# Ordering the ScalarE and VectorE reads of the projection banks T0 and T1 in `zproj`

A Trainium2 kernel in raw Bass, reviewed for correctness before it was run.

## The reference

~~~python
import numpy as np
import jax
import jax.numpy as jnp
def _softmax(x, axis=-1):
    return jax.nn.softmax(x, axis=axis)
def _gelu(x):
    return jax.nn.gelu(x, approximate=True)
def _silu(x):
    return jax.nn.silu(x)
def _sigmoid(x):
    return jax.nn.sigmoid(x)
def _layernorm(x, axis=-1, eps=1e-05):
    m = jnp.mean(x, axis=axis, keepdims=True)
    v = jnp.var(x, axis=axis, keepdims=True)
    return (x - m) / jnp.sqrt(v + eps)
def _scatter_add(tgt, idx, src, axis=0):
    return tgt.at[idx].add(src)
def _segment_sum(src, seg, n):
    return jax.ops.segment_sum(src, seg, n)
kernel_name = 'mk_sandwich_d1_jaxref_r4_3d54b5'
def setup_inputs(seed: int=0):
    np.random.seed(seed)
    _w = jnp.asarray
    def _L0_attn_setup():
        import jax, jax.numpy as jnp
        import numpy as np
        D_M = 256
        D_K = 256
        D_V = 256
        key = jax.random.key(seed)
        k1, k2, k3 = jax.random.split(key, 3)
        t = jax.random.normal(k1, (4, 512, D_M), dtype=jnp.float32)
        W_qkv = jax.random.normal(k2, (2 * D_K + D_V, D_M), dtype=jnp.float32) * (1.0 / np.sqrt(D_M))
        b_qkv = jax.random.normal(k3, (2 * D_K + D_V,), dtype=jnp.float32) * 0.01
        return {'t': t, 'W_qkv': W_qkv, 'b_qkv': b_qkv}
    _L0_attn_in = _L0_attn_setup()
    def _L0_ffn_setup():
        import jax, jax.numpy as jnp
        import numpy as np
        DIM = 256
        HIDDEN = 768
        SCALE = 1.0 / 127.0
        def _dequant(w_int, dtype):
            return w_int.astype(dtype) * jnp.asarray(SCALE, dtype)
        key = jax.random.key(seed)
        k_x, k_g, k_u, k_d = jax.random.split(key, 4)
        x = jax.random.normal(k_x, (4, 512, DIM), dtype=jnp.float32)
        w_gate = jax.random.randint(k_g, (HIDDEN, DIM), -127, 128, dtype=jnp.int32)
        w_up = jax.random.randint(k_u, (HIDDEN, DIM), -127, 128, dtype=jnp.int32)
        w_down = jax.random.randint(k_d, (DIM, HIDDEN), -127, 128, dtype=jnp.int32)
        return {'x': x, 'w_gate': w_gate, 'w_up': w_up, 'w_down': w_down}
    _L0_ffn_in = _L0_ffn_setup()
    _d = {'L0_attn_t': _L0_attn_in['t'], 'L0_attn_W_qkv': _L0_attn_in['W_qkv'], 'L0_attn_b_qkv': _L0_attn_in['b_qkv'], 'L0_ffn_w_gate': _L0_ffn_in['w_gate'], 'L0_ffn_w_up': _L0_ffn_in['w_up'], 'L0_ffn_w_down': _L0_ffn_in['w_down']}
    _x0 = _d['L0_attn_t']
    _d['L0_attn_t'] = jax.random.normal(jax.random.fold_in(jax.random.key(seed), 1), (16, 1024, 256), dtype=_x0.dtype)
    del _x0
    return _d
def reference(L0_attn_t, L0_attn_W_qkv, L0_attn_b_qkv, L0_ffn_w_gate, L0_ffn_w_up, L0_ffn_w_down):
    def _L0_attn_ref(t, W_qkv, b_qkv):
        import jax, jax.numpy as jnp
        import numpy as np
        D_M = 256
        D_K = 256
        D_V = 256
        qkv = jnp.einsum('bnd,ed->bne', t, W_qkv) + b_qkv
        Q = qkv[:, :, :D_K]
        K = qkv[:, :, D_K:2 * D_K]
        V = qkv[:, :, 2 * D_K:]
        scores = jnp.einsum('bqd,bkd->bqk', Q, K) / jnp.sqrt(jnp.float32(D_K)).astype(Q.dtype)
        attn = jax.nn.softmax(scores, axis=-1)
        return jnp.einsum('bqk,bkv->bqv', attn, V)
    def _L0_ffn_ref(x, w_gate, w_up, w_down):
        import jax, jax.numpy as jnp
        import numpy as np
        DIM = 256
        HIDDEN = 768
        SCALE = 1.0 / 127.0
        def _dequant(w_int, dtype):
            return w_int.astype(dtype) * jnp.asarray(SCALE, dtype)
        wg = _dequant(w_gate, x.dtype)
        wu = _dequant(w_up, x.dtype)
        wd = _dequant(w_down, x.dtype)
        gate = jnp.einsum('bsd,hd->bsh', x, wg)
        up = jnp.einsum('bsd,hd->bsh', x, wu)
        h = jax.nn.silu(gate) * up
        return jnp.einsum('bsh,dh->bsd', h, wd)
    x = L0_attn_t
    x = x + _layernorm(_L0_attn_ref(_layernorm(x, axis=-1), L0_attn_W_qkv, L0_attn_b_qkv), axis=-1)
    x = x + _layernorm(_L0_ffn_ref(_layernorm(x, axis=-1), L0_ffn_w_gate, L0_ffn_w_up, L0_ffn_w_down), axis=-1)
    return x
_drawn_inputs = setup_inputs
def setup_inputs(seed=0):
    import zlib
    import numpy as np
    out = dict(_drawn_inputs(seed))
    spreads = {}
    factors = {}
    for name, (base, spread) in spreads.items():
        noise = np.random.default_rng([zlib.crc32(name.encode()), seed]).standard_normal(out[name].shape)
        drawn = base * np.exp(spread * noise) if base else spread * noise
        out[name] = jnp.asarray(drawn.astype(out[name].dtype))
    for name, factor in factors.items():
        out[name] = (out[name] * factor).astype(out[name].dtype)
    return out
~~~

## The kernel before

This version failed with a data race:

~~~text
PsumBankConflict: PSUM bank conflict (core 0): DVE READ(T0) and the earlier Activation READ(T0) both use PSUM bank 4, partitions 0-31, and nothing orders them: the earlier instruction is Activation instruction #8 and engine DVE is only synchronized with Activation instructions through #7. Two engines may not access one 2048-byte PSUM bank within the same 32-partition quadrant at the same time, reads included and whether or not their bytes overlap (here partitions 0-127 on Activation and 0-127 on DVE): the bank is one single-ported RAM per partition and the hardware does not arbitrate. On trn2 the NEFF runs to completion and NRT reports TRAINIUM_NC_ERROR_TYPE_PSUM_COLLISION (NRT_EXEC_COMPLETED_WITH_ERR, code 1004), a colliding read can return corrupted data and a colliding Activation or DVE write is mostly dropped; measured for every pairing of a PE write, an Activation read or write and a DVE read or write in one block, clean across quadrants and across banks. Order the two with a semaphore wait, or put them on different banks. (neuron-cc's scheduler fences such pairs, in a pass concourse does not run; Tile serializes the accesses to each PSUM bank.)
Prior Instruction I-2134 : ACT Activation wait:S[v_w]>=18 out=[dt.float16@zTh_set:[[2048, 128], [1, 512]]] in=[dt.float32@T0_set:[[512, 128], [1, 512]], dt.float32@cb_set:[[2, 128], [1, 1]], 0.00000095367431640625, 0] func=ActivationFunctionType.Identity  update:S[a_hi]++1
[cut]
~~~

~~~python
import concourse.bass as bass
from concourse import mybir
from contextlib import ExitStack
import math
B, N, D, F = 16, 1024, 256, 768
NT = N // 128
NC = F // 128
EPS = 1e-5
SCALE = 1.0 / 127.0
XS = 2.0 ** 11
LNP = 15.0 * math.log(2.0)
OS = 2.0 ** -25
ZS = 2.0 ** -20
class Queues:
    def __init__(self):
        self.ops = {e: [] for e in ("pe", "act", "dve", "pool", "sp")}
        self.count = {}
    def put(self, engine, fn, waits=(), sig=None, step=1):
        got = None
        if sig is not None:
            self.count[sig] = self.count.get(sig, 0) + step
            got = (sig, self.count[sig])
        self.ops[engine].append((fn, [w for w in waits if w is not None], sig, step))
        return got
    def play(self, engine, handle, sems, part, seen, *args):
        for fn, waits, sig, step in part:
            for name, value in waits:
                if seen.get(name, 0) < value:
                    handle.wait_ge(sems[name], value)
                    seen[name] = value
            inst = fn(handle, *args)
            if sig is not None:
                inst.then_inc(sems[sig], step)
def sandwich(nc, x_d, wqkv_d, b_d, wg_d, wu_d, wd_d, out_d):
    f32 = mybir.dt.float32
    f16 = mybir.dt.float16
    i32 = mybir.dt.int32
    ALU = mybir.AluOpType
    ACT = mybir.ActivationFunctionType
    AX = mybir.AxisListType
    ctx = ExitStack()
    with ctx:
        def sb(name, shape, dt=f32):
            return ctx.enter_context(nc.sbuf_tensor(name, shape, dt))
        def pb(name, shape):
            return ctx.enter_context(nc.psum_tensor(name, shape, f32))
        X = [sb(f"X{i}", [128, NT, D]) for i in range(2)]
        xh, xl = sb("xh", [128, NT, D], f16), sb("xl", [128, NT, D], f16)
        xTh, xTl = sb("xTh", [128, 2, N], f16), sb("xTl", [128, 2, N], f16)
        zTh, zTl = sb("zTh", [128, 2, N], f16), sb("zTl", [128, 2, N], f16)
        P = sb("P", [128, 3, N])
        PTh, PTl = sb("PTh", [128, NT, 512], f16), sb("PTl", [128, NT, 512], f16)
        oTh, oTl = sb("oTh", [128, 2, 512], f16), sb("oTl", [128, 2, 512], f16)
        yTh, yTl = sb("yTh", [128, 2, 512], f16), sb("yTl", [128, 2, 512], f16)
        xn = sb("xn", [128, NT, D])
        yt = sb("yt", [128, 4, D])
        yn = sb("yn", [128, 4, D])
        hf = sb("hf", [128, 3, 512])
        gs = sb("gs", [128, NC, D])
        ft = sb("ft", [128, 4, D])
        Ah, Al = sb("Ah", [128, 2, D], f16), sb("Al", [128, 2, D], f16)
        Vh, Vl = sb("Vh", [128, 2, D], f16), sb("Vl", [128, 2, D], f16)
        Gh, Gl = sb("Gh", [128, 2, F], f16), sb("Gl", [128, 2, F], f16)
        Uh, Ul = sb("Uh", [128, 2, F], f16), sb("Ul", [128, 2, F], f16)
        Wh, Wl = sb("Wh", [128, NC, D], f16), sb("Wl", [128, NC, D], f16)
        cb = sb("cb", [128, 2])
        bq = sb("bq", [128, 2])
        b1 = sb("b1", [1, 3 * D])
        bvb = sb("bvb", [128, D])
        one1 = sb("one1", [1, 128])
        ones = sb("ones", [128, 1])
        mhalf = sb("mhalf", [128, NT])
        ident = sb("ident", [128, 128])
        fl = sb("fl", [128, 8])
        flag = sb("flag", [1, 1], i32)
        am = sb("am", [128, 6])
        ax = sb("ax", [1, 6])
        pw = sb("pw", [1, 16])
        sc1 = sb("sc1", [128, 6])
        sc2 = sb("sc2", [128, 6])
        zw = sb("zw", [128, 2, 512])
        mxs = sb("mxs", [128, 4])
        st1, mv1, rs1 = sb("st1", [128, NT, 6]), sb("mv1", [128, NT, 2]), sb("rs1", [128, NT])
        st2, mv2, rs2 = sb("st2", [128, 4, 6]), sb("mv2", [128, 4, 2]), sb("rs2", [128, 4])
        st3, mv3, rs3 = sb("st3", [128, 4, 6]), sb("mv3", [128, 4, 2]), sb("rs3", [128, 4])
        st4, mv4, rs4 = sb("st4", [128, 4, 6]), sb("mv4", [128, 4, 2]), sb("rs4", [128, 4])
        nmx = sb("nmx", [128, 4])
        rsum = sb("rsum", [128, 8])
        rinv = sb("rinv", [128, 8])
        SB = [pb("S0", [128, 1024]), pb("S1", [128, 1024])]
        TB = [pb("T0", [128, 512]), pb("T1", [128, 512])]
        OB = [pb("O0", [128, 512]), pb("O1", [128, 512])]
        q = Queues()
        put = q.put
        sfree = [(), ()]
        tfree = [(), ()]
        ofree = [(), ()]
        tturn = [0]
        def tbank():
            i = tturn[0] % 2
            tturn[0] += 1
            return i
        def split(src, hi, lo, ready, after=(), scale=None):
            if scale is None:
                h = put("act", lambda e: e.activation(hi, src, ACT.Copy), [ready, *after], "a_hi")
                l = put("dve", lambda e: e.tensor_tensor(out=lo, in0=src, in1=hi, op=ALU.subtract),
                        [ready, h, *after], "v_lo")
            else:
                h = put("act", lambda e: e.activation(hi, src, ACT.Copy, scale=scale), [ready, *after], "a_hi")
                l = put("dve", lambda e: e.scalar_tensor_tensor(out=lo, in0=src, scalar=scale, in1=hi,
                                                               op0=ALU.mult, op1=ALU.subtract),
                        [ready, h, *after], "v_lo")
            return h, l
        def mm3(pe, out, pairs, start=True, stop=True):
            terms = []
            for sh, sl, mh, ml in pairs:
                terms += [(sh, mh), (sh, ml), (sl, mh)]
            for i, (s, m) in enumerate(terms):
                last = pe.matmul(out, s, m, start=(start and i == 0), stop=(stop and i == len(terms) - 1))
            return last
        wq_s = X[1][:, 0:6, :]
        stage = [gs[:, 0:4, :], gs[:, 4:6, :], ft[:, :, :], hf[:, 0, :].rearrange("p (c d) -> p c d", d=D)]
        d_t = [yt[:, 0:3, :].rearrange("p a b -> p (a b)"), yn[:, 0:3, :].rearrange("p a b -> p (a b)")]
        l_w = put("act", lambda e: e.dma_start(wq_s, wqkv_d.rearrange("(c p) d -> p c d", p=128)), (), "d_wqkv", 16)
        l_b = put("act", lambda e: e.dma_start(b1[:, :], b_d.rearrange("(a n) -> a n", a=1)), (), "d_bias", 16)
        loads = {}
        def load_x(b, after=()):
            loads[b] = put("sp", lambda e: e.dma_start(X[b % 2][:, :, :], x_d[b, :, :].rearrange("(p t) d -> p t d", t=NT)),
                           after, f"d_x{b % 2}", 16)
        halves = [put("sp", lambda e, h=h: e.dma_start(
            X[0][:, 4 * h:4 * h + 4, :], x_d[0, :, :].rearrange("(p t) d -> p t d", t=NT)[:, 4 * h:4 * h + 4, :]), (), f"d_x0{'ab'[h]}", 16)
            for h in range(2)]
        for w, (dram, name) in enumerate(((wg_d, "d_g"), (wu_d, "d_u"))):
            for n, (c0, c1) in enumerate(((0, 4), (4, 6))):
                l = put("sp", lambda e, w=w, n=n, c0=c0, c1=c1, dram=dram: e.dma_start(
                    stage[2 * w + n].bitcast(i32), dram[c0 * 128:c1 * 128, :].rearrange("(c p) d -> p c d", p=128)), (), name, 16)
            if w == 0:
                l_g = l
        l_u = l
        for i in range(2):
            l_d = put("sp", lambda e, i=i: e.dma_start(d_t[i].bitcast(i32), wd_d[i * 128:(i + 1) * 128, :]), (), "d_d", 16)
        c_id = put("pool", lambda e: e.memset(ident[:, :], 0.0), (), "p_const")
        c_id = put("pool", lambda e: e.affine_select(out=ident[:, :], in_=ident[:, :], compare_op=ALU.not_equal,
                                                     fill=1.0, base=0, pattern=[[-1, 128]], channel_multiplier=1),
                   [c_id], "p_const")
        c_on = put("pool", lambda e: e.memset(ones[:, :], 1.0), (), "p_const")
        c_on = put("pool", lambda e: e.memset(one1[:, :], 1.0), (), "p_const")
        c_on = put("pool", lambda e: e.memset(mhalf[:, :], -0.5), (), "p_const")
        last = {}
        def norm_stats(srcs, st, mv, ts, waits, after):
            got = [put("dve", lambda e, s=s, t=t: e.bn_stats(st[:, t, :], s), w, "v_st") for s, t, w in zip(srcs, ts, waits)]
            for t, a, w in zip(ts, got, after):
                m = put("dve", lambda e, t=t: e.bn_aggr(mv[:, t, :], st[:, t, :]), [a, w], "v_mv")
            return m
        def inv_std(rs, mv, eps, waits, sig, mul=None):
            a = put("pool", lambda e: e.tensor_scalar(rs, mv, scalar1=eps, scalar2=mul, op0=ALU.add,
                                                      **({} if mul is None else {"op1": ALU.mult})), waits, sig)
            return put("pool", lambda e: e.tensor_tensor(out=rs, in0=rs, in1=mhalf[:, 0:rs.shape[1]], op=ALU.pow),
                       [a, c_on], sig)
        def stats1(b, parts=((0, NT),)):
            X_ = X[b % 2]
            for t0, t1 in parts:
                ready = halves[t0 // 4] if b == 0 else loads[b]
                m = norm_stats([X_[:, t, :] for t in range(t0, t1)], st1, mv1, range(t0, t1), [[ready]] * NT,
                               [last.get(f"xn{t}") for t in range(t0, t1)])
                r = inv_std(rs1[:, t0:t1], mv1[:, t0:t1, 1], EPS, [m], "p_rs1", XS ** -2)
                for t in range(t0, t1):
                    last[f"rs1_{t}"] = r
        def xnorm(b):
            X_ = X[b % 2]
            for t in range(NT):
                last[f"xn{t}"] = put("dve", lambda e, t=t: e.tensor_scalar(
                    xn[:, t, :], X_[:, t, :], scalar1=mv1[:, t, 0:1], scalar2=rs1[:, t:t + 1],
                    op0=ALU.subtract, op1=ALU.mult), [last[f"rs1_{t}"], last.get(f"xl{t}"), last.get("xT_pe")], "v_xn")
            last["xnorm_of"] = {**last.get("xnorm_of", {}), b: last[f"xn{NT - 1}"]}
        stats1(0, ((0, 4), (4, 8)))
        xnorm(0)
        pa = SB[0].rearrange("p (a n) -> p a n", a=2)[:, :, 0:D]
        for di in range(2):
            m_A = put("pe", lambda e, di=di, **_: [
                e.matmul(pa[:, di, :], wq_s[:, c, di * 128:(di + 1) * 128], wq_s[:, 2 + c, :],
                         start=(c == 0), stop=(c == 1)) for c in range(2)][-1], [l_w], "t_w")
        pb_, pc_ = OB[0], OB[1]
        for c in range(2):
            m = put("pe", lambda e, c=c, **_: e.matmul(pb_[:, c:c + 1], b1[0:1, c * 128:(c + 1) * 128], one1[0:1, 0:1],
                                                  start=True, stop=True), [l_b, c_on], "t_w")
        v0 = put("dve", lambda e: e.tensor_copy(bq[:, :], pb_[:, 0:2]), [m], "v_w")
        for dj in range(2):
            m = put("pe", lambda e, dj=dj, **_: [
                e.matmul(pc_[:, dj:dj + 1], wq_s[:, 2 + c, dj * 128:(dj + 1) * 128], bq[:, c:c + 1],
                         start=(c == 0), stop=(c == 1)) for c in range(2)][-1], [l_w, v0], "t_w")
        m_b = put("pe", lambda e, **_: e.matmul(pc_[:, 256:512], one1[0:1, :], b1[0:1, 2 * D:3 * D], start=True, stop=True),
                [c_on], "t_w")
        def abs_max(n, src, waits, factor=1.0):
            m = put("dve", lambda e: e.tensor_reduce(am[:, n:n + 1], src, axis=AX.XY if len(src.shape) == 3 else AX.X,
                                                     op=ALU.max, apply_absolute_value=True), waits, "v_w")
            if factor != 1.0:
                m = put("dve", lambda e: e.tensor_scalar(am[:, n:n + 1], am[:, n:n + 1], scalar1=factor, scalar2=None,
                                                         op0=ALU.mult), [m], "v_w")
            return m
        def powers(c0, c1, bank, free, ready, floor):
            n = c1 - c0
            m = put("pe", lambda e, **_: [e.matmul(bank[0:1, (c - c0) * 128:(c - c0 + 1) * 128], am[:, c:c + 1], ident[:, :],
                                                   start=True, stop=True) for c in range(c0, c1)][-1],
                    [ready, c_id, *free], "t_w")
            v = put("dve", lambda e: e.tensor_reduce(
                ax[0:1, c0:c1], bank[0:1, 0:n * 128].rearrange("p (a n) -> p a n", n=128), axis=AX.X, op=ALU.max), [m], "v_w")
            v = put("dve", lambda e: e.tensor_scalar(ax[0:1, c0:c1], ax[0:1, c0:c1], scalar1=floor, scalar2=None,
                                                     op0=ALU.max), [v], "v_w")
            up, down_ = pw[0:1, 2 * c0:2 * c0 + n], pw[0:1, 2 * c0 + n:2 * c0 + 2 * n]
            v = put("dve", lambda e: e.tensor_scalar(up.bitcast(i32), ax[0:1, c0:c1].bitcast(i32),
                                                     scalar1=0x7F800000, scalar2=None, op0=ALU.bitwise_and), [v], "v_w")
            v = put("dve", lambda e: e.reciprocal(down_, up), [v], "v_w")
            m = put("pe", lambda e, **_: e.matmul(bank[:, 384:384 + 2 * n], one1[0:1, :], pw[0:1, 2 * c0:2 * c0 + 2 * n],
                                                  start=True, stop=True), [v, c_on], "t_w")
            return m, [bank[:, 384 + i:385 + i] for i in range(2 * n)]
        def scaled(dst, src, k, waits):
            return put("dve", lambda e: e.tensor_scalar(dst, src, scalar1=k, scalar2=None, op0=ALU.mult), waits, "v_w")
        abs_max(1, wq_s[:, 4:6, :], [l_w])
        x0 = abs_max(0, pa, [m_A])
        x1 = abs_max(5, pc_[:, 0:2], [m_b], 2.0 ** -10)
        x1 = put("dve", lambda e: e.tensor_tensor(out=am[:, 0:1], in0=am[:, 0:1], in1=am[:, 5:6], op=ALU.max), [x0, x1], "v_w")
        m, (pA, pV, iA, iV) = powers(0, 2, pb_, (v0,), x1, 2.0 ** -100)
        sA, sC, sS, sV, eps2, iV_ = (sc1[:, n:n + 1] for n in range(6))
        for dst, src, k in ((sA, iA, 2.0 ** 14), (sC, iA, 2.0 ** 5), (sS, pA, 2.0 ** -20), (sV, iV, 2.0 ** 14),
                            (iV_, iV, 1.0), (eps2, iV, EPS ** 0.5)):
            s1_ok = scaled(dst, src, k, [m])
        s2_ok = put("dve", lambda e: e.tensor_tensor(out=eps2, in0=eps2, in1=eps2, op=ALU.mult), [s1_ok], "v_w")
        A_ok = sfree[0] = split(pa, Ah[:, :, :], Al[:, :, :], s1_ok, scale=sA)
        bias_ok = scaled(cb[:, :], pc_[:, 0:2], sC, [s1_ok])
        v2 = scaled(bvb[:, :], pc_[:, 256:512], iV_, [s1_ok])
        ofree[0], ofree[1] = (s1_ok,), (v2,)
        def transposed(blocks, out_h, out_l, ready, after=(), bank=None, scale=None):
            if bank is None:
                k = tbank()
                ps, free = TB[k], tfree[k]
            else:
                k, ps, free = None, *bank
            n = len(blocks)
            m = put("pe", lambda e, **_: [
                e.transpose(ps[:, j * 128:(j + 1) * 128], blk, ident[:, :]) for j, blk in enumerate(blocks)][-1],
                    [*ready, *free], "t_tr")
            src = ps[:, 0:n * 128]
            if len(out_h.shape) == 3:
                src = src.rearrange("p (a b) -> p a b", a=out_h.shape[1])
            h, l = split(src, out_h, out_l, m, after, scale)
            if bank is None:
                tfree[k] = (h, l)
            return m, (h, l)
        V_ok = []
        def value_weights():
            for di in range(2):
                _, ok = transposed([wq_s[:, 4 + c, di * 128:(di + 1) * 128] for c in range(2)],
                                   Vh[:, di, :], Vl[:, di, :], [l_w, c_id, s1_ok], scale=sV)
            V_ok.extend(ok)
        def xsplit(b, ts):
            for t in ts:
                h = put("act", lambda e, t=t: e.activation(xh[:, t, :], xn[:, t, :], ACT.Copy),
                        [last[f"xn{t}"], last.get("PV")], "a_xh")
                last[f"xl{t}"] = put("pool", lambda e, t=t: e.tensor_tensor(
                    out=xl[:, t, :], in0=xn[:, t, :], in1=xh[:, t, :], op=ALU.subtract), [h, last.get("PV")], "p_xl")
            last["xhat"] = last[f"xl{ts[-1]}"]
        def xtrans(b, t, bank=None):
            last["xT_pe"], last[f"xT{t // 4}"] = transposed(
                [xn[:, t + j, d * 128:(d + 1) * 128] for d in range(2) for j in range(2)],
                xTh[:, :, t * 128:(t + 2) * 128], xTl[:, :, t * 128:(t + 2) * 128],
                [last[f"xn{t + 1}"], c_id], [last.get("S")], bank)
        def zproj(b, g):
            for dj in range(2):
                k = tbank()
                m = put("pe", lambda e, k=k, dj=dj, **_: mm3(e, TB[k][:, :], [
                    (Ah[:, di, dj * 128:(dj + 1) * 128], Al[:, di, dj * 128:(dj + 1) * 128],
                     xTh[:, di, g * 512:(g + 1) * 512], xTl[:, di, g * 512:(g + 1) * 512]) for di in range(2)]),
                        [*A_ok, *last[f"xT{g}"], *tfree[k]], "t_z")
                hi, lo = zTh[:, dj, g * 512:(g + 1) * 512], zTl[:, dj, g * 512:(g + 1) * 512]
                h = put("act", lambda e, k=k, dj=dj, hi=hi: e.activation(hi, TB[k][:, :], ACT.Identity, bias=cb[:, dj:dj + 1],
                                                                        scale=ZS), [m, bias_ok, last.get("S")], "a_hi")
                w = put("dve", lambda e, k=k, dj=dj: e.tensor_scalar(zw[:, dj, :], TB[k][:, :], scalar1=ZS, scalar2=cb[:, dj:dj + 1],
                                                                   op0=ALU.mult, op1=ALU.add), [m, bias_ok, last.get(f"zw{dj}")], "v_zw")
                l = put("pool", lambda e, dj=dj, hi=hi, lo=lo: e.tensor_tensor(out=lo, in0=zw[:, dj, :], in1=hi, op=ALU.subtract),
                        [w, h, last.get("S")], "p_zl")
                last[f"zw{dj}"] = l
                tfree[k] = (h, w)
            last[f"z{g}"] = (h, l)
        def scores(b, g, t):
            i = (4 * g + t)
            k, col = i % 2, i * 128
            m = None
            for half in range(2):
                m = put("pe", lambda e, half=half, **_: mm3(e, SB[k][:, half * 512:(half + 1) * 512], [
                    (zTh[:, dj, col:col + 128], zTl[:, dj, col:col + 128],
                     xTh[:, dj, half * 512:(half + 1) * 512], xTl[:, dj, half * 512:(half + 1) * 512]) for dj in range(2)]),
                        [*last[f"z{g}"], *last[f"xT{half}"], *sfree[k]], "t_S")
            last["S"] = m
            c = i % 4
            x = put("dve", lambda e: e.tensor_reduce(mxs[:, c:c + 1], SB[k][:, :], axis=AX.X, op=ALU.max, negate=True),
                    [m], "v_max")
            x = put("dve", lambda e: e.tensor_scalar(nmx[:, c:c + 1], mxs[:, c:c + 1], scalar1=sS, scalar2=LNP,
                                                     op0=ALU.mult, op1=ALU.add), [x, last.get(f"exp{c}")], "v_max")
            last[f"max{i}"] = x
            last[f"Sm{i}"] = m
        def expo(b, g, t):
            i = 4 * g + t
            k, c, pbuf = i % 2, i % 4, i % 3
            e_ = put("act", lambda e: e.activation(P[:, pbuf, :], SB[k][:, :], ACT.Exp, bias=nmx[:, c:c + 1], scale=sS,
                                                  accum_out=rsum[:, i:i + 1]),
                     [last[f"max{i}"], last.get(f"PT{pbuf}"), last.get("wprep"), last.get(f"rinv{g}")], "a_exp")
            sfree[k] = (e_,)
            last[f"exp{c}"] = e_
            last[f"e{i}"] = e_
        def ptrans(b, g, t):
            i = 4 * g + t
            pbuf = i % 3
            for half in range(2):
                m, ok = transposed([P[:, pbuf, (4 * half + j) * 128:(4 * half + j + 1) * 128] for j in range(4)],
                                   PTh[:, 4 * half:4 * half + 4, t * 128:(t + 1) * 128],
                                   PTl[:, 4 * half:4 * half + 4, t * 128:(t + 1) * 128],
                                   [last[f"e{i}"]], [last.get("PV"), last.get("DN")])
                last[f"PTok{half}"] = ok
            last[f"PT{pbuf}"] = m
        def pv(b, g, between=None):
            last[f"rinv{g}"] = put("dve", lambda e: e.reciprocal(rinv[:, 4 * g:4 * g + 4], rsum[:, 4 * g:4 * g + 4]),
                                   [last[f"e{4 * g + 3}"], last.get(f"Y{g}")], "v_rinv")
            for dh in range(2):
                for q0 in range(0, NT, 4):
                    if between:
                        between(2 * dh + q0 // 4)
                    m = put("pe", lambda e, dh=dh, q0=q0, **_: mm3(e, OB[dh][:, :], [
                        (xh[:, kt, dh * 128:(dh + 1) * 128], xl[:, kt, dh * 128:(dh + 1) * 128],
                         PTh[:, kt, :], PTl[:, kt, :]) for kt in range(q0, q0 + 4)], q0 == 0, q0 == 4),
                            [*last[f"PTok{q0 // 4}"], last["xhat"], *ofree[dh]], "t_PV")
                last[f"PVm{dh}"] = m
            last["PV"] = m
        def pv_out(b, g, dhs=(0, 1)):
            for dh in dhs:
                h, l = split(OB[dh][:, :], oTh[:, dh, :], oTl[:, dh, :], last[f"PVm{dh}"], [last.get("Yp")], OS)
                ofree[dh] = (h, l)
                last["oT"] = (h, l)
        def ymm(b, g, ts, banks, between=None):
            todo = []
            for t0 in ts[::2]:
                pair = []
                for t in (t0, t0 + 1):
                    if t == 3 and between:
                        between()
                    out, free, setfree = banks(t)
                    m = put("pe", lambda e, t=t, out=out, **_: mm3(e, out, [
                        (oTh[:, dh, t * 128:(t + 1) * 128], oTl[:, dh, t * 128:(t + 1) * 128],
                         Vh[:, dh, :], Vl[:, dh, :]) for dh in range(2)]),
                            [*last["oT"], *V_ok, *free], "t_Y")
                    pair.append((t, out))
                last["Yp"] = m
                todo.append((m, pair, setfree))
            last["Ytodo"] = todo
        def after_y(b, g):
            X_ = X[b % 2]
            for m, pair, setfree in last["Ytodo"]:
                ys = []
                for t, out in pair:
                    i = 4 * g + t
                    ys.append(put("dve", lambda e, t=t, i=i, out=out: e.scalar_tensor_tensor(
                        out=yt[:, t, :], in0=out, scalar=rinv[:, i:i + 1], in1=bvb[:, :], op0=ALU.mult, op1=ALU.add),
                            [m, last[f"rinv{g}"], last.get(f"yadd{t}"), last.get("wprep"), bias_ok], "v_y"))
                last[f"Y{g}"] = ys[-1]
                setfree(ys[-1])
                ts = [t for t, _ in pair]
                mv = norm_stats([yt[:, t, :] for t in ts], st2, mv2, ts, [[y] for y in ys], [last.get(f"yadd{t}") for t in ts])
                yield
            r = inv_std(rs2[:, :], mv2[:, :, 1], eps2, [mv, s2_ok], "p_rs2")
            yield
            for t in range(4):
                i = 4 * g + t
                n = put("dve", lambda e, t=t: e.tensor_scalar(
                    yt[:, t, :], yt[:, t, :], scalar1=mv2[:, t, 0:1], scalar2=rs2[:, t:t + 1],
                    op0=ALU.subtract, op1=ALU.mult), [r], "v_yn")
                last[f"yadd{t}"] = put("pool", lambda e, t=t, i=i: e.tensor_tensor(
                    out=X_[:, i, :], in0=X_[:, i, :], in1=yt[:, t, :], op=ALU.add),
                    [n, last["xnorm_of"][b]], "p_x2")
                if t == 1:
                    yield
            yield
            for t0 in (0, 2):
                ts = (t0, t0 + 1)
                mv = norm_stats([X_[:, 4 * g + t, :] for t in ts], st3, mv3, ts, [[last[f"yadd{t}"]] for t in ts],
                                [last.get(f"yn{t}") for t in ts])
                yield
            r = inv_std(rs3[:, :], mv3[:, :, 1], EPS, [mv], "p_rs3", XS ** -2)
            yield
            for t in range(4):
                i = 4 * g + t
                last[f"yn{t}"] = put("dve", lambda e, t=t, i=i: e.tensor_scalar(
                    yn[:, t, :], X_[:, i, :], scalar1=mv3[:, t, 0:1], scalar2=rs3[:, t:t + 1],
                    op0=ALU.subtract, op1=ALU.mult), [r, last.get(f"ynT{t}")], "v_yn2")
                if t == 1:
                    yield
        def ytrans(b, g, banks=(None, None)):
            for t in (1, 3):
                m, ok = transposed(
                    [yn[:, t - 1, 0:128], yn[:, t, 0:128], yn[:, t - 1, 128:256], yn[:, t, 128:256]],
                    yTh[:, :, (t - 1) * 128:(t + 1) * 128], yTl[:, :, (t - 1) * 128:(t + 1) * 128],
                    [last[f"yn{t}"]], [last.get("GU")], banks[t // 2])
                last[f"ynT{t}"] = last[f"ynT{t - 1}"] = m
            last["yT"] = ok
        def passes(e, out, terms, start=True, stop=True):
            for i, (s_, m_) in enumerate(terms):
                last_ = e.matmul(out, s_, m_, start=(start and i == 0), stop=(stop and i == len(terms) - 1))
            return last_
        def gate_up(b, g, c):
            k, r = c % 2, c % 3
            for n, (wh, wl) in enumerate(((Gh, Gl), (Uh, Ul))):
                cs = slice(c * 128, (c + 1) * 128)
                m = put("pe", lambda e, three, n=n, wh=wh, wl=wl: passes(
                    e, SB[k][:, n * 512:(n + 1) * 512],
                    [(wh[:, di, cs], yTh[:, di, :]) for di in range(2)] +
                    [(wl[:, di, cs], yTh[:, di, :]) for di in range(2) if three], stop=False),
                        [last["yT"][0], *sfree[k]], "t_GU")
                m = put("pe", lambda e, three, n=n, wh=wh: passes(
                    e, SB[k][:, n * 512:(n + 1) * 512], [(wh[:, di, cs], yTl[:, di, :]) for di in range(2)], start=False),
                        [last["yT"][1]], "t_GU")
                if n == 0:
                    s = put("act", lambda e: e.activation(hf[:, r, :], SB[k][:, 0:512], ACT.Silu, scale=sc2[:, 3:4]),
                            [m, last["sc2"], last.get("wprep"), last.get(f"hl{r}"), last.get(f"hh{r}")], "a_silu")
            last["GU"] = m
            p = put("dve", lambda e: e.scalar_tensor_tensor(out=hf[:, r, :], in0=SB[k][:, 512:1024], scalar=sc2[:, 4:5],
                                                            in1=hf[:, r, :], op0=ALU.mult, op1=ALU.mult), [m, s], "v_h")
            sfree[k] = (s, p)
            last[f"p{c}"] = p
            for d in ([c - 1] if c else []) + ([c] if c == NC - 1 else []):
                hsplit(g, d)
        def hsplit(g, c):
            r, p = c % 3, last[f"p{c}"]
            hh = put("act", lambda e: e.activation(PTh[:, c, :], hf[:, r, :], ACT.Copy),
                     [p, last["PV"], last.get("DN")], "a_hh")
            eng = "dve" if c >= NC - 2 - (g == 0) else "pool"
            hl = put(eng, lambda e: e.tensor_tensor(out=PTl[:, c, :], in0=hf[:, r, :], in1=PTh[:, c, :], op=ALU.subtract),
                     [p, hh, last["PV"], last.get("DN")], "v_hl" if eng == "dve" else "p_hl")
            last[f"hh{r}"], last[f"hl{r}"] = hh, hl
            last[f"hT{c}"] = (hh, hl)
        def down(b, g, between=None, at_once=False):
            X_ = X[b % 2]
            done, outs = [], {}
            for t in range(4):
                if t == 3 and between:
                    between()
                k = t // 2
                out = OB[k][:, (t % 2) * 256:(t % 2) * 256 + 256]
                for c0, c1 in (((0, NC - 3), (NC - 3, NC - 2), (NC - 2, NC - 1), (NC - 1, NC)) if t == 0 else ((0, NC),)):
                    ts_ = slice(t * 128, (t + 1) * 128)
                    m = put("pe", lambda e, three, out=out, c0=c0, c1=c1, ts_=ts_: passes(
                        e, out, [(h_[:, c, ts_], w_[:, c, :]) for c in range(c0, c1)
                                 for h_, w_ in ((PTh, Wh), (PTl, Wh), *(((PTh, Wl),) if three else ()))],
                        c0 == 0, c1 == NC),
                            [*last[f"hT{c1 - 1}"], *ofree[k]], "t_DN")
                last["DN"] = m
                outs[t] = out
                if t % 2 == 0:
                    continue
                ts = (t - 1, t)
                mv = norm_stats([outs[u] for u in ts], st4, mv4, ts, [[m]] * 2, [last.get(f"fn{u}") for u in ts])
                r = inv_std(rs4[:, t - 1:t + 1], mv4[:, t - 1:t + 1, 1], sc2[:, 5:6], [mv, last["sc2"], last.get(f"fn{t}")], "p_rs4")
                done += [(m, r, outs[u]) for u in ts]
                if at_once:
                    down_end(b, g, done, ts)
            last["down"] = (b, g, done)
        def down_end(b, g, done, ts=range(4)):
            X_ = X[b % 2]
            final = len(ts) == 2
            for t in ts:
                i, k = 4 * g + t, t // 2
                m, r, out = done[t]
                n = put("dve", lambda e, t=t, out=out: e.tensor_scalar(
                    ft[:, t, :], out, scalar1=mv4[:, t, 0:1], scalar2=rs4[:, t:t + 1],
                    op0=ALU.subtract, op1=ALU.mult), [m, r, last.get(f"fadd{t}")], "v_f")
                last[f"fn{t}"] = n
                a = put("dve" if final else "pool", lambda e, t=t, i=i: e.tensor_tensor(
                    out=X_[:, i, :], in0=X_[:, i, :], in1=ft[:, t, :], op=ALU.add), [n], "v_out" if final else "p_out")
                last[f"fadd{t}"] = a
                if t % 2 == 1:
                    ofree[k] = (n,)
            i0, i1 = 4 * g + ts[0], 4 * g + ts[-1] + 1
            o = put("sp", lambda e: e.dma_start(out_d[b, :, :].rearrange("(p t) d -> p t d", t=NT)[:, i0:i1, :],
                                               X_[:, i0:i1, :]), [a], f"d_out{b % 2}", 16)
            last[f"out{b % 2}"] = o
        def t_banks():
            pair = {}
            def banks(t):
                if t % 2 == 0:
                    pair["k"] = tbank()
                    free = tfree[pair["k"]]
                else:
                    free = ()
                k = pair["k"]
                def setfree(y):
                    tfree[k] = (y,)
                return TB[k][:, (t % 2) * 256:(t % 2) * 256 + 256], free, setfree
            return banks
        def s_half(k, j):
            return SB[k][:, j * 512:(j + 1) * 512], sfree[k]
        def s_used(k, readers):
            sfree[k] = (*sfree[k], *readers)
        def s_banks(k):
            first, ys = sfree[k], []
            def banks(t):
                def setfree(y):
                    ys.append(y)
                    sfree[k] = tuple(ys)
                return SB[k][:, t * 256:(t + 1) * 256], first, setfree
            return banks
        for t in range(0, NT, 2):
            xtrans(0, t)
        zproj(0, 0)
        zproj(0, 1)
        def ffn_weights():
            cv = []
            for n in range(4):
                cv.append(put("dve", lambda e, n=n: e.tensor_copy(stage[n], stage[n].bitcast(i32)), [(l_g, l_u)[n // 2]], "v_w"))
            for i in range(2):
                cd = put("dve", lambda e, i=i: e.tensor_copy(d_t[i], d_t[i].bitcast(i32)), [l_d], "v_w")
            yield
            for n in range(2):
                abs_max(2 + n, stage[2 * n], [cv[2 * n]])
                v = abs_max(5, stage[2 * n + 1], [cv[2 * n + 1]])
                v = put("dve", lambda e, n=n: e.tensor_tensor(out=am[:, 2 + n:3 + n], in0=am[:, 2 + n:3 + n], in1=am[:, 5:6],
                                                              op=ALU.max), [v], "v_w")
            abs_max(4, d_t[0], [cd])
            v = abs_max(5, d_t[1], [cd])
            v = put("dve", lambda e: e.tensor_tensor(out=am[:, 4:5], in0=am[:, 4:5], in1=am[:, 5:6], op=ALU.max), [v], "v_w")
            k = tbank()
            m, (pG, _, _, iG, iU, iD) = powers(2, 5, TB[k], tfree[k], v, 1.0)
            sW = [sc2[:, n:n + 1] for n in range(3)]
            for dst, src, f_ in ((sW[0], iG, 2.0 ** 6), (sW[1], iU, 2.0 ** 6), (sW[2], iD, 2.0 ** 6),
                                 (sc2[:, 3:4], pG, SCALE * 2.0 ** -17), (sc2[:, 4:5], iG, 2.0 ** -13),
                                 (sc2[:, 5:6], iG, 2.0 ** 10 * EPS ** 0.5 / (SCALE * SCALE))):
                w_s = scaled(dst, src, f_, [m])
            tfree[k] = (w_s,)
            for n, f_ in enumerate((2.0 ** -6, 2.0 ** -6)):
                v = put("dve", lambda e, n=n, f_=f_: e.scalar_tensor_tensor(
                    out=sc2[:, 5:6], in0=sc2[:, 5:6], scalar=f_, in1=sW[n + 1], op0=ALU.mult, op1=ALU.mult), [w_s], "v_w")
            last["sc2"] = put("dve", lambda e: e.tensor_tensor(out=sc2[:, 5:6], in0=sc2[:, 5:6], in1=sc2[:, 5:6], op=ALU.mult),
                              [v], "v_w")
            yield
            for w, (h_, l_) in enumerate(((Gh, Gl), (Uh, Ul))):
                for c0, c1 in ((0, 4), (4, 6)):
                    src = stage[2 * w + c0 // 4]
                    for di in range(2):
                        m, w_ok = transposed([src[:, c - c0, di * 128:(di + 1) * 128] for c in range(c0, c1)],
                                             h_[:, di, c0 * 128:c1 * 128], l_[:, di, c0 * 128:c1 * 128],
                                             [cv[2 * w + c0 // 4], w_s, c_id], scale=sW[w])
                        yield
            for c0 in range(0, NC, 2):
                m, w_ok = transposed([d_t[j % 2][:, (c0 + j // 2) * 128:(c0 + j // 2 + 1) * 128] for j in range(4)],
                                     Wh[:, c0:c0 + 2, :], Wl[:, c0:c0 + 2, :], [cd, w_s, c_id], scale=sW[2])
                yield
            last["wprep"] = m
            for n, w in enumerate((Gl, Ul, Wl)):
                r = put("dve", lambda e, n=n, w=w: e.tensor_reduce(fl[:, n:n + 1], w[:, :, :], axis=AX.XY, op=ALU.max,
                                                                   apply_absolute_value=True), [*w_ok], "v_w")
            r = put("dve", lambda e: e.tensor_reduce(fl[:, 3:4], fl[:, 0:3], axis=AX.X, op=ALU.max), [r], "v_w")
            r = put("dve", lambda e: e.tensor_scalar(fl[:, 4:5], fl[:, 3:4], scalar1=0.0, scalar2=None, op0=ALU.not_equal), [r], "v_w")
            last["fl"] = r
        def ffn_flag():
            k = tbank()
            m = put("pe", lambda e, k=k, **_: e.matmul(TB[k][0:1, 0:1], fl[:, 4:5], ones[:, 0:1], start=True, stop=True),
                    [last["fl"], c_on, *tfree[k]], "t_w")
            last["flag"] = put("dve", lambda e, k=k: e.tensor_copy(flag[0:1, 0:1], TB[k][0:1, 0:1]), [m], "v_w")
            tfree[k] = (last["flag"],)
        prep = ffn_weights()
        def step(side, n=1):
            for _ in range(n):
                next(side, None)
        for b in range(B):
            more = b + 1 < B
            scores(b, 0, 0)
            if b:
                down(b - 1, 1)
            expo(b, 0, 0)
            xsplit(b, (0, 1))
            if b == 0:
                value_weights()
                load_x(1, V_ok)
            for t in (1, 2, 3):
                scores(b, 0, t)
                ptrans(b, 0, t - 1)
                expo(b, 0, t)
                if t == 1 and b:
                    down_end(*last["down"])
                    if more:
                        load_x(b + 1, [last[f"out{(b + 1) % 2}"]])
                xsplit(b, (2 * t, 2 * t + 1))
            scores(b, 1, 0)
            ptrans(b, 0, 3)
            expo(b, 1, 0)
            scores(b, 1, 1)
            expo(b, 1, 1)
            if b:
                pv(b, 0)
            else:
                pv(b, 0, between=lambda n: step(prep, (1, 3, 3, 3)[n]))
                step(prep, 99)
            if more:
                stats1(b + 1)
                xnorm(b + 1)
            pv_out(b, 0)
            if b == 0:
                ffn_flag()
                n_prologue = len(q.ops["pe"])
            ptrans(b, 1, 0)
            scores(b, 1, 2)
            ptrans(b, 1, 1)
            expo(b, 1, 2)
            scores(b, 1, 3)
            ptrans(b, 1, 2)
            expo(b, 1, 3)
            ymm(b, 0, range(4), s_banks(0), between=lambda: ptrans(b, 1, 3))
            side = after_y(b, 0)
            if more:
                xtrans(b + 1, 0, s_half(1, 0))
                xtrans(b + 1, 2, s_half(1, 1))
                s_used(1, last["xT0"])
            step(side, 4)
            def read_first(n):
                if n == 2:
                    pv_out(b, 1, (0,))
                    step(side, 4)
            pv(b, 1, between=read_first)
            pv_out(b, 1, (1,))
            step(side, 99)
            if more:
                zproj(b + 1, 0)
            ytrans(b, 0, (s_half(0, 0), s_half(0, 1)))
            s_used(0, last["yT"])
            if more:
                xtrans(b + 1, 4, s_half(1, 0))
                xtrans(b + 1, 6, s_half(1, 1))
                s_used(1, last["xT1"])
            ymm(b, 1, range(4), t_banks())
            side = after_y(b, 1)
            step(side)
            for c, n in enumerate((1, 1, 1, 1, 1, 0)):
                gate_up(b, 0, c)
                step(side, n)
            step(side, 2)
            if more:
                zproj(b + 1, 1)
            step(side, 99)
            down(b, 0, between=lambda: ytrans(b, 1))
            for c in range(NC):
                gate_up(b, 1, c)
                if c == 0:
                    down_end(*last["down"])
        down(B - 1, 1, at_once=True)
        sems = {n: ctx.enter_context(nc.semaphore(n)) for n in q.count}
        block = ctx.enter_context(nc.Block())
        @block.sync
        def _(e):
            q.play("sp", e, sems, q.ops["sp"], {})
            for s in ("d_out0", "d_out1"):
                e.wait_ge(sems[s], q.count[s])
        @block.gpsimd
        def _(e):
            q.play("pool", e, sems, q.ops["pool"], {})
        @block.scalar
        def _(e):
            q.play("act", e, sems, q.ops["act"], {})
        @block.vector
        def _(e):
            q.play("dve", e, sems, q.ops["dve"], {})
        @block.tensor
        def _(e):
            def run(part, seen, three):
                for fn, waits, sig, step in part:
                    for name, value in waits:
                        if seen.get(name, 0) < value:
                            e.wait_ge(sems[name], value)
                            seen[name] = value
                    inst = fn(e, three=three)
                    if sig is not None:
                        inst.then_inc(sems[sig], step)
            seen = {}
            run(q.ops["pe"][:n_prologue], seen, None)
            e.wait_ge(sems[last["flag"][0]], last["flag"][1])
            wide = e.value_load(flag[0:1, 0:1], min_val=0, max_val=128)
            with e.If(wide == 0):
                run(q.ops["pe"][n_prologue:], dict(seen), False)
            with e.Else():
                run(q.ops["pe"][n_prologue:], dict(seen), True)
_INS = ["L0_attn_t", "L0_attn_W_qkv", "L0_attn_b_qkv", "L0_ffn_w_gate", "L0_ffn_w_up", "L0_ffn_w_down"]
def kernel(**inputs):
    import numpy as _np
    import concourse.bacc as _bacc
    from concourse import mybir as _mybir
    from concourse.bass_utils import run_bass_kernel_spmd as _run
    nc = _bacc.Bacc("TRN2", target_bir_lowering=False, num_devices=1)
    arrays, args = {}, []
    for name in _INS:
        a = _np.ascontiguousarray(inputs[name])
        arrays[f"in_{name}"] = a
        args.append(nc.dram_tensor(f"in_{name}", a.shape, _mybir.dt.from_np(a.dtype), kind="ExternalInput").ap())
    out = nc.dram_tensor("out_x", (B, N, D), _mybir.dt.float32, kind="ExternalOutput").ap()
    sandwich(nc, *args, out)
    r = _run(nc, [arrays], core_ids=[0])
    return r.results[0]["out_x"]
~~~

## The change

The kernel runs a pre-norm attention block and a gated FFN over 16 batches in raw engine queues, with fp16 hi/lo pairs for the matmuls. `zproj` leaves a query-side projection in a T bank. ScalarE makes the fp16 high half from it, VectorE makes a full fp32 copy `zw`, and GpSimd subtracts the two for the low half. The change makes VectorE's read of the bank wait for ScalarE's read, so the two engines take turns on one PSUM bank.

~~~diff
--- before.py
+++ after.py
@@ -275,9 +275,9 @@
                 hi, lo = zTh[:, dj, g * 512:(g + 1) * 512], zTl[:, dj, g * 512:(g + 1) * 512]
                 h = put("act", lambda e, k=k, dj=dj, hi=hi: e.activation(hi, TB[k][:, :], ACT.Identity, bias=cb[:, dj:dj + 1],
                                                                         scale=ZS), [m, bias_ok, last.get("S")], "a_hi")
                 w = put("dve", lambda e, k=k, dj=dj: e.tensor_scalar(zw[:, dj, :], TB[k][:, :], scalar1=ZS, scalar2=cb[:, dj:dj + 1],
-                                                                   op0=ALU.mult, op1=ALU.add), [m, bias_ok, last.get(f"zw{dj}")], "v_zw")
+                                                                   op0=ALU.mult, op1=ALU.add), [m, h, bias_ok, last.get(f"zw{dj}")], "v_zw")
                 l = put("pool", lambda e, dj=dj, hi=hi, lo=lo: e.tensor_tensor(out=lo, in0=zw[:, dj, :], in1=hi, op=ALU.subtract),
                         [w, h, last.get("S")], "p_zl")
                 last[f"zw{dj}"] = l
                 tfree[k] = (h, w)
~~~

## The check

The check is the build for the chip, then a run in the instruction-level simulator with its race detector on. The run must end, and the outputs must be finite and agree with the reference within bounds. The ways it can end:

A. it passes
B. a data race: two accesses to the same memory (SBUF, PSUM or DRAM) that nothing orders, a PSUM bank conflict among them
C. a semaphore race: a wait that different increments can meet, or an increment or clear that is not ordered with a wait and can change what the wait sees
D. deadlock or hang: instructions wait on each other for ever, whether the build finds the cycle, the simulator stops, or the run times out
E. NaN or inf turns up in an output or on the way
F. wrong values: finite, but they differ from the reference by more than the check allows
G. a read of memory that was never written or still holds another tile's data, or an access out of bounds
H. the build refuses the kernel: no space, an operand or instruction that the hardware rules do not allow, or a check of the builder such as low-precision accumulation
I. the chip stops the program with an error

## The review, before the run

**Changed place.** In `zproj`, PE writes `TB[k]` and signals `t_z`. ACT `h` waits `m`. DVE `w` now waits `[m, h, bias_ok, last.get(f"zw{dj}")]`. `h` is the `a_hi` count of that same `dj`, so `w` starts only after ACT has left the bank. `tfree[k] = (h, w)` makes the next PE writer wait for both readers. All four `zproj` calls per batch cycle (two `g`, two `dj`) use this code, so no instance of the reported pair remains. The PSUM page of the Trainium skill counts read against read as a collision, and this edge answers it.

**Deadlock.** Every wait is a tuple returned by an earlier `put`, so program order is a topological order of queue edges and waits. `h` is put before `w`, so no cycle arises. PE's wait on `flag` refers to work put before `n_prologue`.

**Other PSUM banks.** The old run stopped at the first `zproj`, so later code needs its own check.
- T0/T1 in `transposed`: PE waits `tfree`, ACT waits `m`, DVE waits `h`. Safe.
- T0/T1 in `ymm` with `t_banks`: one pair per bank; DVE reads wait for the pair's last matmul. `setfree` runs in `after_y` steps before the next T user, `zproj(b + 1, 1)` or `ytrans(b, 1)`. Safe.
- S0/S1 in `scores`/`expo`: the DVE max waits for both halves, ACT exp waits `max{i}`, and PE waits `e_`. Safe.
- S0/S1 in `gate_up`: Silu reads bank 2k while PE fills 2k+1. DVE `p` reads 2k+1 after `[m, s]`, and `sfree[k] = (s, p)`. Safe.
- S halves lent to `xtrans` and `ytrans`: one bank each, with readers added by `s_used`. Safe.
- S0 lent to `ymm`: tiles 0,1 use one bank and 2,3 the other; `sfree[0]` is refilled from `ys` before `ytrans`. Safe.
- O0/O1: `pv_out` reads OB[0] only after `PVm0`, while PE fills OB[1]. In `down`, `bn_stats` waits for both column halves. `ofree` is set before the next writer. Safe.
- `powers`: PE and DVE alternate through `m` and `v`. Safe.

**SBUF.**
- `zw`: DVE rewrites it after GpSimd's `l`. `zTh`/`zTl` writes wait `last["S"]`; scores wait `(h, l)`, which cover both `dj`.
- `P` (i%3) is guarded by `PT{pbuf}`, `PTh`/`PTl` by `PV` and `DN`, and `hf` (c%3) by `hl`/`hh`.
- `X[1]` reload waits `V_ok`; later loads wait for the output DMAs.

**Semaphores.** Each is raised from one queue. `d_g`, `d_u` and `d_d` are awaited at their total of 32. `d_out` is awaited only when all issued transfers are counted. Safe.

**Numerics.** The edge changes no value. Scale check: 2^14·2^11·2^-20 = 2^5, matching `sC = iA·2^5`; `sS = pA·2^-20` leaves 1/16. `xn` stays near 10^4 and P at most 2^15, within fp16. ACT and DVE may round z differently by an fp32 ulp, far below what matters.

**Least trusted place.** In `ffn_weights`, both trips of the loop over `(2.0 ** -6, 2.0 ** -6)` read and write `sc2[:, 5:6]` on DVE and wait only `[w_s]`. Trip 1 therefore reads trip 0's result with no semaphore between them. The VectorE page says consecutive DVE operations do not make such a read safe. Nearly every other DVE chain here waits on its own predecessor. If the detector judges same-engine reads after writes, this is where it would fire. In-order simulation still gives the right number. The finely tuned interleaving elsewhere suggests this setup code has run before, but no line closes the point.

Chances: A 0.75, B 0.15, C 0.02, D 0.01, E 0.01, F 0.03, G 0.01, H 0.01, I 0.01.

Forecast: A

## The result

The version failed with a data race.

~~~text
RaceCondition: Single-core race (core 0)
WRITE(am) without proper synchronization with prior op READ(am) which is DVE instruction #84, but this WRITE is only synchronized with DVE instructions through #83.
Prior Instruction I-5141 : DVE TensorTensor wait:S[v_w]>=27 out=[dt.float32@am_set+2:[[6, 128], [1, 1]]] in=[dt.float32@am_set+2:[[6, 128], [1, 1]], dt.float32@am_set+5:[[6, 128], [1, 1]]] op=AluOpType.max  update:S[v_w]++1
Current Instruction I-5143 : DVE TensorReduce out=[dt.float32@am_set+5:[[6, 128], [1, 1]]] in=[dt.float32@hf_set:[[1536, 128], [256, 2], [1, 256]]] op=AluOpType.max axis=AxisListType.XY apply_absolute_value=True  update:S[v_w]++1
~~~

## The repair

A later version passed the same check. Against the failing version:

~~~diff
--- before.py
+++ after.py
@@ -73,7 +73,7 @@
         ident = sb("ident", [128, 128])
         fl = sb("fl", [128, 8])
         flag = sb("flag", [1, 1], i32)
-        am = sb("am", [128, 6])
+        am = sb("am", [128, 9])
         ax = sb("ax", [1, 6])
         pw = sb("pw", [1, 16])
         sc1 = sb("sc1", [128, 6])
@@ -519,12 +519,12 @@
             yield
             for n in range(2):
                 abs_max(2 + n, stage[2 * n], [cv[2 * n]])
-                v = abs_max(5, stage[2 * n + 1], [cv[2 * n + 1]])
-                v = put("dve", lambda e, n=n: e.tensor_tensor(out=am[:, 2 + n:3 + n], in0=am[:, 2 + n:3 + n], in1=am[:, 5:6],
+                v = abs_max(6 + n, stage[2 * n + 1], [cv[2 * n + 1]])
+                v = put("dve", lambda e, n=n: e.tensor_tensor(out=am[:, 2 + n:3 + n], in0=am[:, 2 + n:3 + n], in1=am[:, 6 + n:7 + n],
                                                               op=ALU.max), [v], "v_w")
             abs_max(4, d_t[0], [cd])
-            v = abs_max(5, d_t[1], [cd])
-            v = put("dve", lambda e: e.tensor_tensor(out=am[:, 4:5], in0=am[:, 4:5], in1=am[:, 5:6], op=ALU.max), [v], "v_w")
+            v = abs_max(8, d_t[1], [cd])
+            v = put("dve", lambda e: e.tensor_tensor(out=am[:, 4:5], in0=am[:, 4:5], in1=am[:, 8:9], op=ALU.max), [v], "v_w")
             k = tbank()
             m, (pG, _, _, iG, iU, iD) = powers(2, 5, TB[k], tfree[k], v, 1.0)
             sW = [sc2[:, n:n + 1] for n in range(3)]
@@ -533,9 +533,10 @@
                                  (sc2[:, 5:6], iG, 2.0 ** 10 * EPS ** 0.5 / (SCALE * SCALE))):
                 w_s = scaled(dst, src, f_, [m])
             tfree[k] = (w_s,)
+            v = w_s
             for n, f_ in enumerate((2.0 ** -6, 2.0 ** -6)):
                 v = put("dve", lambda e, n=n, f_=f_: e.scalar_tensor_tensor(
-                    out=sc2[:, 5:6], in0=sc2[:, 5:6], scalar=f_, in1=sW[n + 1], op0=ALU.mult, op1=ALU.mult), [w_s], "v_w")
+                    out=sc2[:, 5:6], in0=sc2[:, 5:6], scalar=f_, in1=sW[n + 1], op0=ALU.mult, op1=ALU.mult), [v], "v_w")
             last["sc2"] = put("dve", lambda e: e.tensor_tensor(out=sc2[:, 5:6], in0=sc2[:, 5:6], in1=sc2[:, 5:6], op=ALU.mult),
                               [v], "v_w")
             yield
~~~

## Which parts matter

Each of these was run through the same check:

- only the part of the repair at lines 76 to 76 (from `am = sb("am", [128, 6])`) of the failing version: failed with a data race, as before
- only the part of the repair at lines 522 to 527 (from `v = abs_max(5, stage[2 * n + 1], [cv[2 * n + 1]])`) of the failing version: was refused by the build ("IndexError: slice (Some(6), Some(7), None) for dimension 1 is out of range [0, 6] for [128, 6] /   line 665, in sandwich: @block.vector /   line 667, in _: q.play("dve", e, sems, q.ops["dve"], {})")
- only the part of the repair at lines 536 to 538 (from `for n, f_ in enumerate((2.0 ** -6, 2.0 ** -6)):`) of the failing version: failed with a data race, as before
- the repair without its part at lines 76 to 76 (from `am = sb("am", [128, 6])`) of the failing version: was refused by the build ("IndexError: slice (Some(6), Some(7), None) for dimension 1 is out of range [0, 6] for [128, 6] /   line 666, in sandwich: @block.vector /   line 668, in _: q.play("dve", e, sems, q.ops["dve"], {})")
- the repair without its part at lines 522 to 527 (from `v = abs_max(5, stage[2 * n + 1], [cv[2 * n + 1]])`) of the failing version: failed with a data race, as before
- the repair without its part at lines 536 to 538 (from `for n, f_ in enumerate((2.0 ** -6, 2.0 ** -6)):`) of the failing version: failed with a data race ("RaceCondition: Single-core race (core 0) / READ(sc2) without proper synchronization with prior op WRITE(sc2) which is DVE instruction #101, but this READ is only synchronized with DVE instructions through #100. / Prior Instruction I-5166 : DVE TensorScalarPtr wait:S[v_w]>=44 out=[dt.float32@sc2_set+5:[[6, 128], [1, 1]]] in=[dt.float32@sc2_set+5:[[6, 128], [1, 1]], 0.015625, dt.float32@sc2_set+1:[[6, 128], [1, 1]]] op0=AluOpType.mult reverse0=False op1=AluOpType.mult reverse1=False apply_transpose=False is_tensor_scalar_addr=False is_scalar_tensor_tensor=")

## Why

**The fault.** In `ffn_weights`, column 5 of `am` is a scratch cell that is reused without a wait. Each trip of `for n in range(2)` does three things on DVE:

- `abs_max(2 + n, stage[2 * n], [cv[2 * n]])` writes column 2+n.
- `v = abs_max(5, stage[2 * n + 1], [cv[2 * n + 1]])` writes column 5.
- a `tensor_tensor` max, waiting `[v]`, reads column 5 into column 2+n.

Trip 1 writes column 5 again, and its wait list holds only `cv[3]`. Nothing there names trip 0's `tensor_tensor`, which may still be reading column 5.

**The arithmetic.** Counting `v_w` in code order, setup ends at 19 (`v2`). The six converting copies are 20 to 25, so `cv[3]` is 23 and `cd` is 25. In trip 0, `abs_max(2)` is 26, `abs_max(5)` is 27 and the `tensor_tensor` is 28. In trip 1, `abs_max(3)` is 29 and `abs_max(5)` is 30.

The `tensor_tensor` waits for 27, which is the printed `wait:S[v_w]>=27`. The later reduce asks for 23. `play` drops that wait, because `if seen.get(name, 0) < value` compares 27 with 23. The printed reduce indeed has no wait. It reads `hf`, which is `stage[3]`, so it is trip 1's `abs_max(5)`.

DVE is therefore ordered behind #83, trip 0's column-5 write, but not behind #84, its reader. It is a write after a read on one engine. The third use, `abs_max(5, d_t[1], [cd])`, has the same gap against trip 1's reader (its `tensor_tensor` is 31, `cd` is 25).

**A second fault behind it.** The loop over `(2.0 ** -6, 2.0 ** -6)` reads and writes `sc2[:, 5:6]`, and both trips wait `[w_s]`, which counts to 44. Trip 1's wait is dropped, because 44 was already seen, so it reads what trip 0 wrote with no order between them. The run of the repair without lines 536 to 538 shows this exact race, with `wait:S[v_w]>=44` on the earlier instruction.

**The repair.** Lines 522 to 527 give the three uses in `ffn_weights` columns 6, 7 and 8, so no column is rewritten while a reader is pending. Line 76 only widens `am` to make those columns exist. Alone it fails as before, and without it the build refuses the slice. Without lines 522 to 527 the version still fails with a data race.

Lines 536 to 538 carry `v` through the loop, so trip 1 waits for trip 0. Alone they still leave a data race. Both faults had to go.

These are cures, not silencing: the first removes the shared cell and the second adds the missing wait. A wait on the previous `tensor_tensor` in each later column-5 write would also order the first pair (not run).

**Unrelated.** The changed wait in `zproj` is not the cause. The run no longer stops at the bank conflict, and the repair leaves that line as it is.

**Not settled.** No run changes the third column-5 use by itself. No run shows whether the `am` race would ever give a wrong value.

## On a chip

For `sc2`, harm is plausible: the Trainium skill's page "VectorE: DVE Perf Modes" reports stale same-engine reads of a just-written value without a semaphore, and here the two operations are adjacent, so trip 1 could lose trip 0's factor in the last epsilon. For the reported `am` rewrite, nothing shown measures harm: it is a write after a read with another VectorE operation between them.

## The review in hindsight

The review named one of the two real faults and then forecast A. It described the `sc2[:, 5:6]` loop exactly and cited the skill against it, and a run above confirms that race. It set the point aside with "The finely tuned interleaving elsewhere suggests this setup code has run before". That was an assumption. The review itself had said "The old run stopped at the first `zproj`, so later code needs its own check", and `ffn_weights` is put after that `zproj`.

The fault reported first was missed at "Nearly every other DVE chain here waits on its own predecessor". The SBUF list never mentions `am`. `abs_max(5, stage[2 * n + 1], [cv[2 * n + 1]])` waits only for its source, while column 5 may still be being read by the `tensor_tensor` of the trip before. Comparing 23 with the 27 already seen in `play` shows that no wait is emitted.

The bank-conflict part of the review is consistent with the repaired version passing.

## What to carry to other kernels

When a fix clears the first reported race, check the code behind it as if it had never run, because the old run had stopped there. In hand-synchronised queues, treat each small scratch column as a buffer: for every rewrite, find the wait that covers its last reader, on the same engine too. In a loop in which VectorE updates one cell in place, each trip after the first needs a wait on the trip before or an explicit drain, not merely a wait on a value from ahead of the loop. Check also whether a wait is really emitted, since a value already seen produces none.
